# GpSimd's second copy of the block output for the expert stage: its operands, and the semaphores between GpSimd and VectorE around it

A Trainium2 kernel in raw Bass, reviewed for correctness before it was run.

## The reference

~~~python
import numpy as np
import jax
import jax.numpy as jnp
def _softmax(x, axis=-1):
    return jax.nn.softmax(x, axis=axis)
def _gelu(x):
    return jax.nn.gelu(x, approximate=True)
def _silu(x):
    return jax.nn.silu(x)
def _sigmoid(x):
    return jax.nn.sigmoid(x)
def _layernorm(x, axis=-1, eps=1e-05):
    m = jnp.mean(x, axis=axis, keepdims=True)
    v = jnp.var(x, axis=axis, keepdims=True)
    return (x - m) / jnp.sqrt(v + eps)
def _scatter_add(tgt, idx, src, axis=0):
    return tgt.at[idx].add(src)
def _segment_sum(src, seg, n):
    return jax.ops.segment_sum(src, seg, n)
kernel_name = 'mk_vit_tower_cls_d1_tok_img256_r4_590122'
def setup_inputs(seed: int=0):
    np.random.seed(seed)
    _w = jnp.asarray
    def _rec_inputs():
        import jax
        import jax.numpy as jnp
        _rk = jax.random.key(seed)
        x = -0.000202321 + 1.00025 * jax.random.normal(jax.random.fold_in(_rk, 1), (16, 64, 56, 56), jnp.float32)
        cls_tok = 0.02 * jax.random.normal(jax.random.fold_in(_rk, 5), (1, 1, 64), jnp.float32)
        return (x, cls_tok)
    x, cls_tok = _rec_inputs()
    def _L0_tok_setup():
        import jax, jax.numpy as jnp
        import numpy as np
        B, C, H, W = (8, 64, 56, 56)
        K = 3
        def _unfold3x3(x):
            b, c, h, w = x.shape
            xp = jnp.pad(x, ((0, 0), (0, 0), (1, 1), (1, 1)))
            patches = jnp.stack([xp[:, :, i:i + h, j:j + w] for i in range(K) for j in range(K)], axis=2)
            return patches.reshape(b, c * K * K, h * w).transpose(0, 2, 1)
        key = jax.random.key(seed)
        ks = jax.random.split(key, 8)
        d = C * K * K
        s1 = 1.0 / np.sqrt(d)
        s2 = 1.0 / np.sqrt(C)
        return {'x': jax.random.normal(ks[0], (B, C, H, W), jnp.float32), 'W1': jax.random.uniform(ks[1], (d, C), jnp.float32, -s1, s1), 'b1': jax.random.uniform(ks[2], (C,), jnp.float32, -s1, s1), 'W2': jax.random.uniform(ks[3], (C, d), jnp.float32, -s2, s2), 'b2': jax.random.uniform(ks[4], (d,), jnp.float32, -s2, s2), 'W3': jax.random.uniform(ks[5], (d, C), jnp.float32, -s1, s1), 'b3': jax.random.uniform(ks[6], (C,), jnp.float32, -s1, s1)}
    _L0_tok_all = _L0_tok_setup()
    _L0_tok_in = {k: v for k, v in _L0_tok_all.items() if k in ('W1', 'b1', 'W2', 'b2', 'W3', 'b3')}
    del _L0_tok_all
    def _L0_attn_setup():
        import jax, jax.numpy as jnp
        import numpy as np
        EPS_NORM = 1e-06
        EPS_ATTN = 1e-06
        HEADS = 8
        def rmsnorm(x, w):
            ms = jnp.mean(x * x, axis=-1, keepdims=True)
            return w * (x * jax.lax.rsqrt(ms + EPS_NORM))
        def linear_attention(x, w_qkv, w_out, b_out):
            B, N, D = x.shape
            hd = D // HEADS
            qkv = (x @ w_qkv).reshape(B, N, 3, HEADS, hd)
            q, k, v = (qkv[:, :, 0], qkv[:, :, 1], qkv[:, :, 2])
            q = jax.nn.elu(q) + 1.0
            k = jax.nn.elu(k) + 1.0
            kv = jnp.einsum('bnhd,bnhm->bhdm', k, v)
            z = 1.0 / (jnp.einsum('bnhd,bhd->bnh', q, k.sum(axis=1)) + EPS_ATTN)
            out = jnp.einsum('bnhd,bhdm,bnh->bnhm', q, kv, z)
            out = out.reshape(B, N, D)
            return out @ w_out + b_out
        key = jax.random.key(seed)
        ks = jax.random.split(key, 4)
        B, N, D = (16, 2048, 64)
        x = jax.random.normal(ks[0], (B, N, D), dtype=jnp.float32)
        w_norm1 = jnp.ones((D,), dtype=jnp.float32)
        w_qkv = jax.random.normal(ks[1], (D, 3 * D), dtype=jnp.float32) * 0.02
        w_out = jax.random.normal(ks[2], (D, D), dtype=jnp.float32) * 0.02
        b_out = jnp.zeros((D,), dtype=jnp.float32)
        w_norm2 = jnp.ones((D,), dtype=jnp.float32)
        return {'x': x, 'w_norm1': w_norm1, 'w_qkv': w_qkv, 'w_out': w_out, 'b_out': b_out, 'w_norm2': w_norm2}
    _L0_attn_all = _L0_attn_setup()
    _L0_attn_in = {k: v for k, v in _L0_attn_all.items() if k in ('w_norm1', 'w_qkv', 'w_out', 'b_out', 'w_norm2')}
    del _L0_attn_all
    def _L0_ffn_setup():
        import jax, jax.numpy as jnp
        import numpy as np
        E, D, H, TOP_K = (6, 64, 64, 2)
        ROUTER_H = D // 2
        key = jax.random.key(seed)
        ks = jax.random.split(key, 12)
        s = 1.0 / np.sqrt(D)
        sh = 1.0 / np.sqrt(H)
        sr = 1.0 / np.sqrt(ROUTER_H)
        return {'features': jax.random.normal(ks[0], (8, 1024, D), dtype=jnp.float32), 'router_w1': jax.random.uniform(ks[1], (D, ROUTER_H), jnp.float32, -s, s), 'router_b1': jnp.zeros((ROUTER_H,), jnp.float32), 'router_w2': jax.random.uniform(ks[2], (ROUTER_H, E), jnp.float32, -sr, sr), 'router_b2': jnp.zeros((E,), jnp.float32), 'expert_w1': jax.random.uniform(ks[3], (E, D, H), jnp.float32, -s, s), 'expert_b1': jnp.zeros((E, H), jnp.float32), 'expert_w2': jax.random.uniform(ks[4], (E, H, H), jnp.float32, -sh, sh), 'expert_b2': jnp.zeros((E, H), jnp.float32), 'expert_w3': jax.random.uniform(ks[5], (E, H, D), jnp.float32, -sh, sh), 'expert_b3': jnp.zeros((E, D), jnp.float32)}
    _L0_ffn_all = _L0_ffn_setup()
    _L0_ffn_in = {k: v for k, v in _L0_ffn_all.items() if k in ('router_w1', 'router_b1', 'router_w2', 'router_b2', 'expert_w1', 'expert_b1', 'expert_w2', 'expert_b2', 'expert_w3', 'expert_b3')}
    del _L0_ffn_all
    return {'x': x, 'cls_tok': cls_tok, 'L0_tok_W1': _L0_tok_in['W1'], 'L0_tok_b1': _L0_tok_in['b1'], 'L0_tok_W2': _L0_tok_in['W2'], 'L0_tok_b2': _L0_tok_in['b2'], 'L0_tok_W3': _L0_tok_in['W3'], 'L0_tok_b3': _L0_tok_in['b3'], 'L0_attn_w_norm1': _L0_attn_in['w_norm1'], 'L0_attn_w_qkv': _L0_attn_in['w_qkv'], 'L0_attn_w_out': _L0_attn_in['w_out'], 'L0_attn_b_out': _L0_attn_in['b_out'], 'L0_attn_w_norm2': _L0_attn_in['w_norm2'], 'L0_ffn_router_w1': _L0_ffn_in['router_w1'], 'L0_ffn_router_b1': _L0_ffn_in['router_b1'], 'L0_ffn_router_w2': _L0_ffn_in['router_w2'], 'L0_ffn_router_b2': _L0_ffn_in['router_b2'], 'L0_ffn_expert_w1': _L0_ffn_in['expert_w1'], 'L0_ffn_expert_b1': _L0_ffn_in['expert_b1'], 'L0_ffn_expert_w2': _L0_ffn_in['expert_w2'], 'L0_ffn_expert_b2': _L0_ffn_in['expert_b2'], 'L0_ffn_expert_w3': _L0_ffn_in['expert_w3'], 'L0_ffn_expert_b3': _L0_ffn_in['expert_b3']}
def reference(x, cls_tok, L0_tok_W1, L0_tok_b1, L0_tok_W2, L0_tok_b2, L0_tok_W3, L0_tok_b3, L0_attn_w_norm1, L0_attn_w_qkv, L0_attn_w_out, L0_attn_b_out, L0_attn_w_norm2, L0_ffn_router_w1, L0_ffn_router_b1, L0_ffn_router_w2, L0_ffn_router_b2, L0_ffn_expert_w1, L0_ffn_expert_b1, L0_ffn_expert_w2, L0_ffn_expert_b2, L0_ffn_expert_w3, L0_ffn_expert_b3):
    import jax
    import jax.numpy as jnp
    def _L0_tok_ref(x, W1, b1, W2, b2, W3, b3):
        import jax, jax.numpy as jnp
        import numpy as np
        B, C, H, W = (8, 64, 56, 56)
        K = 3
        def _unfold3x3(x):
            b, c, h, w = x.shape
            xp = jnp.pad(x, ((0, 0), (0, 0), (1, 1), (1, 1)))
            patches = jnp.stack([xp[:, :, i:i + h, j:j + w] for i in range(K) for j in range(K)], axis=2)
            return patches.reshape(b, c * K * K, h * w).transpose(0, 2, 1)
        t = _unfold3x3(x)
        h1 = jax.nn.relu(jnp.einsum('bld,dc->blc', t, W1) + b1)
        s = jax.nn.sigmoid(jnp.einsum('blc,cd->bld', h1, W2) + b2)
        out = jnp.einsum('bld,dc->blc', t * s, W3) + b3
        return out
    def _L0_attn_ref(x, w_norm1, w_qkv, w_out, b_out, w_norm2):
        import jax, jax.numpy as jnp
        import numpy as np
        EPS_NORM = 1e-06
        EPS_ATTN = 1e-06
        HEADS = 8
        def rmsnorm(x, w):
            ms = jnp.mean(x * x, axis=-1, keepdims=True)
            return w * (x * jax.lax.rsqrt(ms + EPS_NORM))
        def linear_attention(x, w_qkv, w_out, b_out):
            B, N, D = x.shape
            hd = D // HEADS
            qkv = (x @ w_qkv).reshape(B, N, 3, HEADS, hd)
            q, k, v = (qkv[:, :, 0], qkv[:, :, 1], qkv[:, :, 2])
            q = jax.nn.elu(q) + 1.0
            k = jax.nn.elu(k) + 1.0
            kv = jnp.einsum('bnhd,bnhm->bhdm', k, v)
            z = 1.0 / (jnp.einsum('bnhd,bhd->bnh', q, k.sum(axis=1)) + EPS_ATTN)
            out = jnp.einsum('bnhd,bhdm,bnh->bnhm', q, kv, z)
            out = out.reshape(B, N, D)
            return out @ w_out + b_out
        h = x + linear_attention(rmsnorm(x, w_norm1), w_qkv, w_out, b_out)
        return h + rmsnorm(h, w_norm2)
    def _L0_ffn_ref(features, router_w1, router_b1, router_w2, router_b2, expert_w1, expert_b1, expert_w2, expert_b2, expert_w3, expert_b3):
        import jax, jax.numpy as jnp
        import numpy as np
        E, D, H, TOP_K = (6, 64, 64, 2)
        ROUTER_H = D // 2
        rh = jax.nn.relu(features @ router_w1 + router_b1)
        expert_logits = jax.nn.softmax(rh @ router_w2 + router_b2, axis=-1)
        top_w, top_i = jax.lax.top_k(expert_logits, TOP_K)
        routing_weights = jax.nn.softmax(top_w, axis=-1)
        h1 = jax.nn.relu(jnp.einsum('bsd,edh->bseh', features, expert_w1) + expert_b1)
        h2 = jax.nn.relu(jnp.einsum('bseh,ehf->bsef', h1, expert_w2) + expert_b2)
        expert_out = jnp.einsum('bsef,efo->bseo', h2, expert_w3) + expert_b3
        sel = jnp.take_along_axis(expert_out, top_i[:, :, :, None], axis=2)
        combined = jnp.sum(sel * routing_weights[..., None], axis=2)
        return combined
    h = _L0_tok_ref(x, L0_tok_W1, L0_tok_b1, L0_tok_W2, L0_tok_b2, L0_tok_W3, L0_tok_b3)
    h = jnp.concatenate([jnp.broadcast_to(cls_tok, (h.shape[0], 1, h.shape[2])), h], axis=1)
    h = h + _L0_attn_ref(_layernorm(h, axis=-1), L0_attn_w_norm1, L0_attn_w_qkv, L0_attn_w_out, L0_attn_b_out, L0_attn_w_norm2)
    h = h + _L0_ffn_ref(_layernorm(h, axis=-1), L0_ffn_router_w1, L0_ffn_router_b1, L0_ffn_router_w2, L0_ffn_router_b2, L0_ffn_expert_w1, L0_ffn_expert_b1, L0_ffn_expert_w2, L0_ffn_expert_b2, L0_ffn_expert_w3, L0_ffn_expert_b3)
    return h
_drawn_inputs = setup_inputs
def setup_inputs(seed=0):
    import zlib
    import numpy as np
    out = dict(_drawn_inputs(seed))
    spreads = {'L0_attn_w_norm1': (1.0, 0.6),
     'L0_attn_b_out': (0.0, 0.1),
     'L0_attn_w_norm2': (1.0, 0.2),
     'L0_ffn_router_b1': (0.0, 0.451),
     'L0_ffn_router_b2': (0.0, 0.3),
     'L0_ffn_expert_b1': (0.0, 0.8),
     'L0_ffn_expert_b2': (0.0, 0.65),
     'L0_ffn_expert_b3': (0.0, 0.287)}
    factors = {'cls_tok': 38.438, 'L0_tok_b1': 8.0, 'L0_attn_w_qkv': 8.0, 'L0_attn_w_out': 8.0}
    for name, (base, spread) in spreads.items():
        noise = np.random.default_rng([zlib.crc32(name.encode()), seed]).standard_normal(out[name].shape)
        drawn = base * np.exp(spread * noise) if base else spread * noise
        out[name] = jnp.asarray(drawn.astype(out[name].dtype))
    for name, factor in factors.items():
        out[name] = (out[name] * factor).astype(out[name].dtype)
    return out
~~~

## The kernel before

This version passed the check below.

Parts that the change does not touch are left out, as marked.

~~~python
from contextlib import ExitStack
import numpy as np
import concourse.bass as bass
from concourse import mybir
F32 = mybir.dt.float32
F32R = mybir.dt.float32r
I32 = mybir.dt.int32
ALU = mybir.AluOpType
ACT = mybir.ActivationFunctionType
AX_X = mybir.AxisListType.X
B, C, H, W = 16, 64, 56, 56
HEADS, HD = 8, 8
E, RH = 6, 32
TOKENS = H * W + 1
P = 128
PW = W + 2
ROWS = 8
CHUNKS = H // ROWS
N = ROWS * W
TILE, NT = 112, 4
PAIRS = B // 2
NCLS = PAIRS
UNITS = 9
XC_LEN = 9 * PW + W
XR_LEN = 7 * PW + W
EPS_LN, EPS_RMS, EPS_ATT = 1e-5, 1e-6, 1e-6
OFFSET_PAIRS = [((0, 0), (0, 1)), ((1, 0), (1, 1)), ((2, 0), (2, 1)), ((0, 2), (1, 2))]
LAST_OFFSET = (2, 2)
# ... lines 29 to 41 left out
COLS, PACK_W = columns()
SPLIT_W = COLS["eb3"][1]
def build(nc, xpad, pack, out):
    ctx = ExitStack()
    with ctx:
        def sb(name, shape, dt=F32):
            return ctx.enter_context(nc.sbuf_tensor(name, shape, dt))
        def sem(name):
            return ctx.enter_context(nc.semaphore(name))
# ... lines 51 to 107 left out
        rx_b = sb("rx_b", [TILE, NT * P])
        sum_b = sb("sum_b", [P, N])
        nrm_b = sb("nrm_b", [P, N])
        h3 = sb("h3", [P, N])
        h3_ffn = sb("h3_ffn", [P, N])
        sq_c = sb("sq_c", [P, N])
        xc_b = sb("xc_b", [P, N])
# ... lines 115 to 120 left out
        G = NT * 2
# ... lines 122 to 136 left out
        ps = ctx.enter_context(nc.psum_tensor("ps", [P, 8, 512], F32))
        S0, S1, L0, L1, M0, F5, F6, F7 = range(8)
        KV = (F7, F5)
# ... lines 140 to 155 left out
        (h1_set, h1lo_set, gated_set, xca_set, var_set, rxa_set, hn_set, u_set, eq1_set, qf_set, ek1_set, kf_set,
         kvsum_set, kvm_set, clsden_set, clsatt_set) = (
            sem(n) for n in ("h1_set", "h1lo_set", "gated_set", "xca_set", "var_set", "rxa_set", "hn_set", "u_set",
                             "eq1_set", "qf_set", "ek1_set", "kf_set", "kvsum_set", "kvm_set", "clsden_set",
                             "clsatt_set"))
        (den_set, zed_set, att_set, h2_set, msb_set, rxb_set, nrm_set, h3_set, xcb_set, varb_set, rxc_set, y_set,
         ylo_set, gate_step, gh_set, res_set) = (
            sem(n) for n in ("den_set", "zed_set", "att_set", "h2_set", "msb_set", "rxb_set", "nrm_set", "h3_set",
                             "xcb_set", "varb_set", "rxc_set", "y_set", "ylo_set", "gate_step", "gh_set",
                             "res_set"))
        rstda_set, rmsb_set, rstdb_set, sumb_set, h3f_set = (
            sem(n) for n in ("rstda_set", "rmsb_set", "rstdb_set", "sumb_set", "h3f_set"))
        GATE_STEPS = 24
        SETUP_DVE = 7
# ... lines 170 to 182 left out
        FULL, CLS = (NT, TILE), (1, NCLS)
        block = ctx.enter_context(nc.Block())
        @block.sync
        def _(sp):
# ... lines 187 to 209 left out
            def load_cur(c, t):
                at, before, stored = reg(c * N), reg(t + 0), reg(48 * t + 48)
                sp.wait_ge(h3_set, before)
                sp.wait_ge(attn_done, before)
                sp.wait_ge(ring_stored, stored)
# ... lines 215 to 217 left out
            def store_ring(c, s, t):
                at, now = reg(c * N), reg(s + 1)
                loaded = None if t is None else reg(48 * t)
                if t is not None:
                    sp.wait_ge(cur_loaded, loaded)
                sp.wait_ge(h_set, now)
# ... lines 224 to 237 left out
            def image(i, first=False, a=True):
# ... lines 239 to 243 left out
                store_ring(CHUNKS - 1, s - 1, None if first else t - 1)
                if not first:
                    store_out(i - 2, CHUNKS - 2, t - 2)
                if a:
                    load_x(i, 1, s + 1)
                load_cur(1, t + 1)
                if a:
                    store_ring(0, s, t)
                if not first:
                    store_out(i - 2, CHUNKS - 1, t - 1)
                with sp.Fori(2, CHUNKS) as c:
# ... lines 255 to 276 left out
        def _(pe):
# ... lines 278 to 321 left out
            def center_a(s, geo, h):
                n = geo[0] * geo[1]
                if s is not 0:
                    pe.wait_ge(h_set, s + 1)
                    pe.wait_ge(kvsum_set, s)
# ... lines 327 to 339 left out
            def kv_prod(s, geo, t=None):
                nt, tw = geo
                if t is not None:
                    pe.wait_ge(y_set, t + 1)
                for k in range(nt):
# ... lines 345 to 362 left out
            def attention(t, s, f):
                pe.wait_ge(cur_loaded, 48 * t)
                if f is not None:
                    pe.wait_ge(res_set, f)
                if s is not None:
                    pe.wait_ge(kf_set, 2 * s)
                for k in range(NT):
# ... lines 370 to 373 left out
            def att_channels(t, f):
                pe.wait_ge(att_set, 2 * t + 2)
                if f is not None:
                    pe.wait_ge(outt_set, f)
                to_channels(F6, att, FULL).then_inc(attc_done, 1)
# ... lines 379 to 390 left out
            def center_b(t, geo):
                n = geo[0] * geo[1]
                pe.wait_ge(h3_set, t + 1)
                pe.matmul(bank(M0, n), cst("center"), h3[:, 0:n], start=True, stop=True).then_inc(ctrb_done, 1)
            def var_mean_b(t, geo):
                pe.wait_ge(sqc_set, t + 1)
# ... lines 397 to 400 left out
            def router(t, geo, s):
                n = geo[0] * geo[1]
                if s is not None:
                    pe.wait_ge(kf_set, 2 * s)
                pe.wait_ge(yhi_set, 2 * t + 2)
# ... lines 406 to 451 left out
            def expert_bias(t, geo, tb):
                n = geo[0] * geo[1]
                pe.wait_ge(gatesc_set, t + 1)
                if tb is not None:
                    pe.wait_ge(sqc_set, tb + 1)
                pe.matmul(bank(M0, n), hi_of("eb3")[0:4 * E], gates_c[:, 0:n], start=True, stop=False)
# ... lines 458 to 470 left out
            def step(s, t, f, geo_t=FULL, geo_f=FULL):
                a, b, x = s is not None, t is not None, f is not None
                if a: w1(s)
                if b and geo_t is FULL: attention(t, s, f)
# ... lines 475 to 544 left out
        def _(act):
# ... lines 546 to 585 left out
            def square_b(t, geo):
                n = geo[0] * geo[1]
                act.wait_ge(h2_set, t + 1)
                act.activation(sq_b[:, 0:n], h2[:, 0:n], ACT.Square).then_inc(sqb_set, 1)
            def center_b(t, geo):
                act.wait_ge(ctrb_done, t + 1)
                center_square(M0, xc_b, sq_c, geo, xcb_set, sqc_set)
            def y_hi(t, geo, f):
                n = geo[0] * geo[1]
                act.wait_ge(y_set, t + 1)
                if f is not None:
                    act.wait_ge(fh1_done, E * (f + 1))
                for img in range(2):
                    act.activation(ys[img][half(img), 0:n], y[half(img), 0:n], ACT.Copy).then_inc(yhi_set, 1)
            def router_relu(t, geo):
                n = geo[0] * geo[1]
                act.wait_ge(router_done, t + 1)
                act.activation(rh[:, 0:n], ps[0:2 * RH, F7, 0:n], ACT.Relu,
                               bias=cst("rb1")[0:2 * RH]).then_inc(rh_set, 1)
            def gate_exp(t, geo):
                nt, tw = geo
                w = 2 * nt * E
                act.wait_ge(gate_step, GATE_STEPS * t + 3)
                act.activation(g_exp[0:tw, 0:w], g_shift[0:tw, 0:w], ACT.Exp).then_inc(gexp_set, 1)
            def gate_exp_top(t, geo):
                nt, tw = geo
                act.wait_ge(gate_step, GATE_STEPS * t + 15)
                act.activation(g_ed[0:tw, 0:2 * nt], g_dif[0:tw, 0:2 * nt], ACT.Exp).then_inc(ged_set, 1)
            def gates_copy(t, geo):
                n = geo[0] * geo[1]
                act.wait_ge(gt_done, t + 1)
                act.activation(gates_c[:, 0:n], ps[0:4 * E, F7, 0:n], ACT.Copy).then_inc(gatesc_set, 1)
            def relu1(t, geo, j):
                n = geo[0] * geo[1]
                act.wait_ge(fh1_done, E * t + j + 1)
                act.wait_ge(fh2_done, E * t + j - 1)
                act.activation(f1[j % 2][:, 0:n], bank(S0, n), ACT.Relu,
                               bias=cst("eb1")[:, j // 2:j // 2 + 1]).then_inc(f1_set, 1)
            def relu2(t, geo, j):
                n = geo[0] * geo[1]
                act.wait_ge(fh2_done, E * t + j + 1)
                act.wait_ge(gh_set, E * t + j - 1)
                act.activation(f2[j % 2][:, 0:n], bank(S1, n), ACT.Relu,
                               bias=cst("eb2")[:, j // 2:j // 2 + 1]).then_inc(f2_set, 1)
            def out_copy(t, geo):
                nt, tw = geo
                act.wait_ge(outt_done, t + 1)
                act.wait_ge(out_stored, 32 * t)
                act.activation(out_t[0:tw, 0:nt * P], ps[0:tw, F6, 0:nt * P], ACT.Copy).then_inc(outt_set, 1)
            def step(s, t, f, geo_t=FULL, geo_f=FULL):
                a, b, x = s is not None, t is not None, f is not None
                if a: unfold_hidden(s)
                if x: router_relu(f, geo_f)
                if a: gate_tanh(s, 0); gate_tanh(s, 1)
                if b and geo_t is FULL: att_copy(t)
                if b and geo_t is CLS:
                    act.wait_ge(clsatt_set, PAIRS)
                    act.wait_ge(wo_done, t)
                    act.activation(att_c[:, 0:NCLS], cls_att[:, :], ACT.Copy).then_inc(attc_set, 1)
                if x: gate_exp(f, geo_f)
                if a: gate_tanh(s, 2)
                if b: square_b(t, geo_t)
                if a: gate_tanh(s, 3); gate_tanh(s, 4); gate_tanh(s, 5)
                if x: gate_exp_top(f, geo_f)
                if a: gate_tanh(s, 6); gate_tanh(s, 7)
                if a: gate_tanh(s, 8)
                if x: gates_copy(f, geo_f)
                if b: center_b(t, geo_t)
                if a: unfold_out(s)
                if x: relu1(f, geo_f, 0); relu1(f, geo_f, 1); relu2(f, geo_f, 0)
                if a: center_a(s, FULL)
                if x: relu1(f, geo_f, 2); relu2(f, geo_f, 1)
                if x: relu1(f, geo_f, 3); relu2(f, geo_f, 2)
                if x: relu1(f, geo_f, 4); relu2(f, geo_f, 3)
                if a: exp_q(s, FULL)
                if x: relu1(f, geo_f, 5)
                if a: exp_k(s, FULL)
                if x: relu2(f, geo_f, 4); relu2(f, geo_f, 5)
                if b: y_hi(t, geo_t, f)
                if x: out_copy(f, geo_f)
            act.wait_ge(pack_loaded, 16)
            act.activation(b2_half[:, :], cst("b2"), ACT.Copy, scale=0.5).then_inc(setup_act, 1)
            act.activation(w3_half[:, :], cst("w3"), ACT.Copy, scale=0.5).then_inc(setup_act, 1)
            act.wait_ge(setup_act, 2)
            act.sem_inc(th_set, UNITS)
            act.sem_inc(h1_set, 1)
            act.sem_inc(xcb_set, 1)
            act.sem_inc(h_set, 1)
            for s_ in (attc_set, sqb_set, sqc_set, rh_set, gexp_set, ged_set, gatesc_set, outt_set):
                act.sem_inc(s_, 1)
            act.sem_inc(yhi_set, 2)
            act.sem_inc(f1_set, E)
            act.sem_inc(f2_set, E)
            act.wait_ge(setup_dve, SETUP_DVE)
            center_a(0, CLS)
            exp_q(0, CLS)
            exp_k(0, CLS)
            with act.Fori(0, CHUNKS) as c:
                step(c + 1, None, None)
            step(CHUNKS + 1, 1, None)
            with act.Fori(1, CHUNKS) as c:
                step(c + (CHUNKS + 1), c + 1, c + 0)
            with act.Fori(2, PAIRS) as i:
                with act.Fori(0, CHUNKS) as c:
                    s = i * CHUNKS + c + 1
                    step(s, s - CHUNKS, s - (CHUNKS + 1))
            with act.Fori(0, CHUNKS) as c:
                t = c + ((PAIRS - 1) * CHUNKS + 1)
                step(None, t, t - 1)
            last = PAIRS * CHUNKS
            step(None, last + 1, last, CLS, FULL)
            step(None, None, last + 1, FULL, CLS)
        @block.gpsimd
        def _(pool):
            def power(dst, src, n, tw):
                return pool.tensor_tensor(dst[0:tw, 0:n], src[0:tw, 0:n], exponent[0:tw, 0:n], ALU.pow)
            def rstd_a_(s, geo):
                nt, tw = geo
                pool.wait_ge(var_set, 2 * s + 2)
                power(rstd_a, var_a, 4 * nt, tw).then_inc(rstda_set, 1)
            def sum_b_(t, geo, h):
                n = geo[0] * geo[1]
                pool.wait_ge(h2_set, t + 1)
                pool.wait_ge(h3_set, t)
                pool.tensor_tensor(sum_b[:, 0:n], h[:, 0:n], h2[:, 0:n], ALU.add).then_inc(sumb_set, 1)
            def rms_b_(t, geo):
                nt, tw = geo
                pool.wait_ge(msb_set, t + 1)
                power(rms_b, ms_b, 2 * nt, tw).then_inc(rmsb_set, 1)
            def rstd_b_(t, geo):
                nt, tw = geo
                pool.wait_ge(varb_set, t + 1)
                power(rstd_b, var_b, 2 * nt, tw).then_inc(rstdb_set, 1)
            def keep_h3(f, geo):
                n = geo[0] * geo[1]
                pool.wait_ge(h3_set, f + 1)
                pool.wait_ge(res_set, f)
                pool.tensor_copy(h3_ffn[:, 0:n], h3[:, 0:n]).then_inc(h3f_set, 1)
            def step(s, t, f, geo_t=FULL, geo_f=FULL, h=cur[0]):
                if f is not None:
                    keep_h3(f, geo_f)
                if t is not None:
                    sum_b_(t, geo_t, h)
                    rms_b_(t, geo_t)
                    rstd_b_(t, geo_t)
                if s is not None:
                    rstd_a_(s, FULL)
            pool.wait_ge(setup_dve, SETUP_DVE)
            for s_ in (sumb_set, rmsb_set, rstdb_set, h3f_set):
                pool.sem_inc(s_, 1)
            rstd_a_(0, CLS)
            with pool.Fori(0, CHUNKS) as c:
                step(c + 1, None, None)
            step(CHUNKS + 1, 1, None)
            with pool.Fori(1, CHUNKS) as c:
                step(c + (CHUNKS + 1), c + 1, c + 0)
            with pool.Fori(2, PAIRS) as i:
                with pool.Fori(0, CHUNKS) as c:
                    s = i * CHUNKS + c + 1
                    step(s, s - CHUNKS, s - (CHUNKS + 1))
            with pool.Fori(0, CHUNKS) as c:
                t = c + ((PAIRS - 1) * CHUNKS + 1)
                step(None, t, t - 1)
            last = PAIRS * CHUNKS
            step(None, last + 1, last, CLS, FULL, cls_h)
            step(None, None, last + 1, FULL, CLS)
        @block.vector
        def _(dve):
            def unfold_hidden(s):
                dve.wait_ge(h1_set, s + 1)
                dve.wait_ge(s_done, UNITS * s)
                for img in range(2):
                    dve.tensor_copy(h1s[img][half(img), :], h1[half(img), :]).then_inc(h1hi_set, 1)
                for img in range(2):
                    dve.wait_ge(h1hi_set, 2 * s + 1 + img)
                    dve.tensor_tensor(h1s[img][half(1 - img), :], h1[half(img), :],
                                      h1s[img][half(img), :].bitcast(F32), ALU.subtract).then_inc(h1lo_set, 1)
            def gate_pixels(s, u):
                dve.wait_ge(th_set, UNITS * s + u + 1)
                dve.wait_ge(w3_done, UNITS * s + u - 2)
                dve.scalar_tensor_tensor(as_rows(gated[u % 3][:, :]), as_rows(th[u % 3][:, :]), 1.0, x_view(u),
                                         ALU.add, ALU.mult).then_inc(gated_set, 1)
            def deviations_a(s, geo):
                nt, tw = geo
                n = 2 * nt
                dve.wait_ge(vara_done, s + 1)
                dve.tensor_scalar(var_a[0:tw, 0:n], ps[0:tw, L0, 0:n], EPS_LN, None, ALU.add).then_inc(var_set, 1)
                dve.tensor_scalar(var_a[0:tw, n:2 * n], ps[0:tw, L0, 0:n], 1.0 + EPS_RMS, EPS_LN * EPS_RMS,
                                  ALU.mult, ALU.add).then_inc(var_set, 1)
            def spread_copy(dst, src, nt, tw, done):
                return dve.tensor_copy(dst.rearrange("p (g c) -> p g c", c=C),
                                       src.unsqueeze(2).to_broadcast([tw, 2 * nt, C])).then_inc(done, 1)
            def spread_a(s, geo):
                nt, tw = geo
                dve.wait_ge(rstda_set, s + 1)
                for k in range(2):
                    spread_copy(rx_a[0:tw, k, 0:nt * P], rstd_a[0:tw, 2 * nt * k:2 * nt * (k + 1)], nt, tw, rxa_set)
            def normed_a(s, geo, hn):
                n = geo[0] * geo[1]
                dve.wait_ge(rxa_done, s + 1)
                dve.wait_ge(xca_set, s + 1)
                if s is not 0:
                    dve.wait_ge(ring_stored, 48 * s)
                dve.tensor_tensor(hn[:, 0:n], xc_a[:, 0:n], bank(L1, n), ALU.mult).then_inc(hn_set, 1)
                dve.tensor_tensor(u_a[:, 0:n], xc_a[:, 0:n], bank(L0, n), ALU.mult).then_inc(u_set, 1)
            def elu_q(s, geo, q):
                n = geo[0] * geo[1]
                dve.wait_ge(eq_set, s + 1)
                dve.tensor_scalar(eq1[:, 0:n], eq[:, 0:n], 1.0, None, ALU.min).then_inc(eq1_set, 1)
                dve.wait_ge(eq1_set, s + 1)
                dve.scalar_tensor_tensor(q[:, 0:n], bank(L1, n), 1.0, eq1[:, 0:n], ALU.add, ALU.max).then_inc(qf_set, 1)
            def elu_k(s, geo):
                nt, tw = geo
                dve.wait_ge(ek_set, 2 * s + 2)
                dve.wait_ge(v_set, s + 1)
                dve.tensor_scalar(ek1[0:tw, 0:nt, :], ek[0:tw, 0:nt, :], 1.0, None, ALU.min).then_inc(ek1_set, 1)
                dve.wait_ge(ek1_set, s + 1)
                for b in range((nt + 1) // 2):
                    k = min(2, nt - 2 * b)
                    src = ps[0:tw, KV[b], 0:2 * P * k].rearrange("p (k c) -> p k c", k=k)
                    dve.scalar_tensor_tensor(k_tok[0:tw, 2 * b:2 * b + k, :], src[:, :, 0:P], 1.0,
                                             ek1[0:tw, 2 * b:2 * b + k, :], ALU.add, ALU.max).then_inc(kf_set, 1)
                if nt == 1:
                    dve.sem_inc(kf_set, 1)
            def sum_kv(s):
                dve.wait_ge(kvp_done, s + 1)
                if s is 0:
                    dve.tensor_copy(kv_cls[:, :], bank(L1, P + 2)).then_inc(kvsum_set, 1)
                else:
                    dve.wait_ge(kvsum_set, s)
                    dve.tensor_tensor(kv_sum[:, :], kv_sum[:, :], bank(L1, P + 2), ALU.add).then_inc(kvsum_set, 1)
            def image_end(i, s, t):
                dve.wait_ge(kvsum_set, s)
                if t is not None:
                    dve.wait_ge(attn_done, t)
                    dve.wait_ge(clsatt_set, i)
                lo, _ = COLS["head_mask"]
                dve.tensor_tensor(kv_m[:, 0:P], kv_sum[:, 0:P], packed[:, lo:lo + P], ALU.mult)
                dve.tensor_scalar(kv_m[:, P:], packed[:, lo + P:lo + P + 2 * HEADS], kv_sum[:, P:P + 1], None,
                                  ALU.mult)
                dve.tensor_scalar(k_m[:, :], packed[:, lo:lo + P], kv_sum[:, P:P + 1], None,
                                  ALU.mult).then_inc(kvm_set, 1)
                dve.wait_ge(kvm_set, i + 1)
                dve.tensor_copy(kv_sum[:, :], kv_cls[:, :]).then_inc(clsden_set, 1)
                dve.wait_ge(clsatt_done, i + 1)
                dve.tensor_scalar(cls_den[:, 0:1], ps[:, L1, 1:2], EPS_ATT, None, ALU.add).then_inc(clsden_set, 1)
                dve.wait_ge(clsden_set, 3 * i + 2)
                dve.reciprocal(cls_den[:, 1:2], cls_den[:, 0:1]).then_inc(clsden_set, 1)
                dve.wait_ge(clsden_set, 3 * i + 3)
                dve.tensor_tensor(cls_att[:, bass.ds(i, 1)], cls_den[:, 1:2], ps[:, L1, 0:1],
                                  ALU.mult).then_inc(clsatt_set, 1)
            def attended(t):
                dve.wait_ge(attn_done, t + 1)
                wide = P + 2 * HEADS
                for b in range(2):
                    src = ps[0:TILE, M0 + b, 0:2 * wide].rearrange("p (k c) -> p k c", k=2)
                    dve.tensor_scalar(den[:, 32 * b:32 * b + 32].rearrange("p (k c) -> p k c", k=2),
                                      src[:, :, P:wide], EPS_ATT, None, ALU.add).then_inc(den_set, 1)
                dve.wait_ge(den_set, 2 * t + 2)
                dve.reciprocal(zed[:, :], den[:, :]).then_inc(zed_set, 1)
                dve.wait_ge(zed_set, t + 1)
                for k in range(NT):
                    src = ps[0:TILE, M0 + k // 2, wide * (k % 2):wide * (k % 2) + P]
                    op = dve.tensor_tensor(att[:, k * P:(k + 1) * P].rearrange("p (h c) -> p h c", c=HD),
                                           zed[:, 16 * k:16 * k + 16].unsqueeze(2).to_broadcast([TILE, 16, HD]),
                                           src.rearrange("p (h c) -> p h c", c=HD), ALU.mult)
                    if k % 2 == 1:
                        op.then_inc(att_set, 1)
            def residual(t, geo, hn):
                n = geo[0] * geo[1]
                dve.wait_ge(wo_done, t + 1)
                dve.wait_ge(sumb_set, t)
                dve.scalar_tensor_tensor(h2[:, 0:n], bank(M0, n), cst("bo"), hn[:, 0:n], ALU.add,
                                         ALU.add).then_inc(h2_set, 1)
            def mean_sq_b(t, geo):
                nt, tw = geo
                dve.wait_ge(ms_done, t + 1)
                dve.tensor_scalar(ms_b[0:tw, 0:2 * nt], ps[0:tw, F5, 0:2 * nt], EPS_RMS, None,
                                  ALU.add).then_inc(msb_set, 1)
            def spread_b(t, geo):
                nt, tw = geo
                dve.wait_ge(rmsb_set, t + 1)
                spread_copy(rx_b[0:tw, 0:nt * P], rms_b[0:tw, 0:2 * nt], nt, tw, rxb_set)
            def block_out(t, geo, f):
                n = geo[0] * geo[1]
                dve.wait_ge(rxb_done, t + 1)
                dve.scalar_tensor_tensor(nrm_b[:, 0:n], h2[:, 0:n], cst("norm2"), bank(F5, n), ALU.mult,
                                         ALU.mult).then_inc(nrm_set, 1)
                dve.wait_ge(nrm_set, t + 1)
                dve.wait_ge(sumb_set, t + 1)
                if f is not None:
                    dve.wait_ge(h3f_set, f + 1)
                dve.tensor_tensor(h3[:, 0:n], nrm_b[:, 0:n], sum_b[:, 0:n], ALU.add).then_inc(h3_set, 1)
            def variance_b(t, geo):
                nt, tw = geo
                dve.wait_ge(varb_done, t + 1)
                dve.tensor_scalar(var_b[0:tw, 0:2 * nt], ps[0:tw, F5, 0:2 * nt], EPS_LN, None,
                                  ALU.add).then_inc(varb_set, 1)
            def spread_c(t, geo):
                nt, tw = geo
                dve.wait_ge(rstdb_set, t + 1)
                spread_copy(rx_c[0:tw, 0:nt * P], rstd_b[0:tw, 0:2 * nt], nt, tw, rxc_set)
            def normed_b(t, geo):
                n = geo[0] * geo[1]
                dve.wait_ge(rxc_done, t + 1)
                dve.wait_ge(xcb_set, t + 1)
                dve.tensor_tensor(y[:, 0:n], xc_b[:, 0:n], bank(F5, n), ALU.mult).then_inc(y_set, 1)
            def normed_b_lo(t, geo):
                n = geo[0] * geo[1]
                dve.wait_ge(y_set, t + 1)
                for img in range(2):
                    dve.wait_ge(yhi_set, 2 * t + 1 + img)
                    dve.tensor_tensor(ys[img][half(1 - img), 0:n], y[half(img), 0:n],
                                      ys[img][half(img), 0:n].bitcast(F32), ALU.subtract).then_inc(ylo_set, 1)
            def gates_part(t, geo, part):
                nt, tw = geo
                g, w = 2 * nt, 2 * nt * E
                def flat(x):
                    return x[0:tw, 0:w]
                def grp(x):
                    return x[0:tw, 0:w].rearrange("p (g e) -> p g e", e=E)
                def one(x):
                    return x[0:tw, 0:g]
                def wide(x):
                    return x[0:tw, 0:g].unsqueeze(2).to_broadcast([tw, g, E])
                def after(k):
                    dve.wait_ge(gate_step, GATE_STEPS * t + k)
                if part == 0:
                    dve.wait_ge(logit_done, t + 1)
                    dve.tensor_tensor(flat(g_logit), ps[0:tw, F7, 0:w], cst("rb2")[0:tw, 0:w],
                                      ALU.add).then_inc(gate_step, 1)
                    after(1)
                    dve.tensor_reduce(one(g_max), grp(g_logit), AX_X, ALU.max).then_inc(gate_step, 1)
                    after(2)
                    dve.tensor_tensor(grp(g_shift), grp(g_logit), wide(g_max), ALU.subtract).then_inc(gate_step, 1)
                    return
                if part == 1:
                    dve.wait_ge(gexp_set, t + 1)
                    dve.tensor_reduce(one(g_tot), grp(g_exp), AX_X, ALU.add).then_inc(gate_step, 1)
                    after(4)
                    dve.reciprocal(one(g_inv), one(g_tot)).then_inc(gate_step, 1)
                    after(5)
                    dve.tensor_tensor(grp(g_p), grp(g_exp), wide(g_inv), ALU.mult).then_inc(gate_step, 1)
                    after(6)
                    dve.tensor_reduce(one(g_top), grp(g_p), AX_X, ALU.max).then_inc(gate_step, 1)
                    return
                if part == 2:
                    after(7)
                    dve.tensor_tensor(grp(g_e1), grp(g_p), wide(g_top), ALU.is_equal).then_inc(gate_step, 1)
                    after(8)
                    dve.tensor_tensor(flat(g_w1), flat(g_e1), cst("order")[0:tw, 0:w], ALU.mult).then_inc(gate_step, 1)
                    after(9)
                    dve.tensor_reduce(one(g_i1), grp(g_w1), AX_X, ALU.max).then_inc(gate_step, 1)
                    after(10)
                    dve.tensor_tensor(grp(g_o1), grp(g_w1), wide(g_i1), ALU.is_equal).then_inc(gate_step, 1)
                    after(11)
                    dve.scalar_tensor_tensor(flat(g_rest), flat(g_o1), -4.0, flat(g_p), ALU.mult,
                                             ALU.add).then_inc(gate_step, 1)
                    return
                if part == 3:
                    after(12)
                    dve.tensor_reduce(one(g_top2), grp(g_rest), AX_X, ALU.max).then_inc(gate_step, 1)
                    after(13)
                    dve.tensor_tensor(grp(g_e2), grp(g_rest), wide(g_top2), ALU.is_equal).then_inc(gate_step, 1)
                    dve.tensor_tensor(one(g_dif), one(g_top2), one(g_top), ALU.subtract).then_inc(gate_step, 1)
                    after(14)
                    dve.tensor_tensor(flat(g_w2), flat(g_e2), cst("order")[0:tw, 0:w], ALU.mult).then_inc(gate_step, 1)
                    after(16)
                    dve.tensor_reduce(one(g_i2), grp(g_w2), AX_X, ALU.max).then_inc(gate_step, 1)
                    after(17)
                    dve.tensor_tensor(grp(g_o2), grp(g_w2), wide(g_i2), ALU.is_equal).then_inc(gate_step, 1)
                    return
                dve.wait_ge(ged_set, t + 1)
                dve.tensor_scalar(one(g_one), one(g_ed), 1.0, None, ALU.add).then_inc(gate_step, 1)
                after(19)
                dve.reciprocal(one(g_r1), one(g_one)).then_inc(gate_step, 1)
                after(20)
                dve.tensor_tensor(one(g_r2), one(g_r1), one(g_ed), ALU.mult)
                dve.tensor_tensor(grp(g_a), grp(g_o1), wide(g_r1), ALU.mult).then_inc(gate_step, 1)
                after(21)
                dve.tensor_tensor(grp(g_b), grp(g_o2), wide(g_r2), ALU.mult).then_inc(gate_step, 1)
                after(22)
                dve.tensor_tensor(flat(g_sum), flat(g_a), flat(g_b), ALU.add)
                by_tile = g_sum[0:tw, 0:w].rearrange("p (n e) -> p n e", n=nt)
                dve.tensor_tensor(g_parts[0:tw, 0:nt, 0, :], g_a[0:tw, 0:w].rearrange("p (n e) -> p n e", n=nt),
                                  g_b[0:tw, 0:w].rearrange("p (n e) -> p n e", n=nt), ALU.add).then_inc(gate_step, 1)
                after(23)
                dve.tensor_tensor(g_parts[0:tw, 0:nt, 1, :], by_tile, g_parts[0:tw, 0:nt, 0, :].bitcast(F32),
                                  ALU.subtract).then_inc(gate_step, 1)
            def gate_hidden(t, geo, j):
                n = geo[0] * geo[1]
                dve.wait_ge(f2_set, E * t + j + 1)
                dve.wait_ge(fgb_done, E * t + j + 1)
                dve.wait_ge(fw3_done, E * t + j - 2)
                dve.tensor_tensor(gh[j % 3][:, 0:n], f2[j % 2][:, 0:n], bank(F6, n), ALU.mult).then_inc(gh_set, 1)
            def result(t, geo):
                n = geo[0] * geo[1]
                dve.wait_ge(fw3_done, E * (t + 1))
                dve.wait_ge(outt_done, t)
                dve.wait_ge(h3f_set, t + 1)
                dve.tensor_tensor(res[:, 0:n], h3_ffn[:, 0:n], bank(M0, n), ALU.add).then_inc(res_set, 1)
            def step(s, t, f, geo_t=FULL, geo_f=FULL, hn=cur[1]):
                a, b, x = s is not None, t is not None, f is not None
                if a: unfold_hidden(s)
                if b and geo_t is FULL: attended(t)
                if a: gate_pixels(s, 0)
                if x: gates_part(f, geo_f, 0)
                if a: gate_pixels(s, 1)
                if x: gates_part(f, geo_f, 1)
                if a: gate_pixels(s, 2)
                if b: residual(t, geo_t, hn)
                if x: gates_part(f, geo_f, 2)
                if a: gate_pixels(s, 3)
                if b: mean_sq_b(t, geo_t)
                if x: gates_part(f, geo_f, 3)
                if a: gate_pixels(s, 4); gate_pixels(s, 5)
                if x: gates_part(f, geo_f, 4)
                if a: gate_pixels(s, 6)
                if b: spread_b(t, geo_t)
                if a: gate_pixels(s, 7)
                if b: block_out(t, geo_t, f)
                if a: gate_pixels(s, 8)
                if b: variance_b(t, geo_t)
                if x: gate_hidden(f, geo_f, 0)
                if a: deviations_a(s, FULL)
                if x: gate_hidden(f, geo_f, 1)
                if b: spread_c(t, geo_t)
# ... lines 1013 to 1034 left out
            dve.sem_inc(gated_set, UNITS)
            for s_ in (den_set, den_set, zed_set, att_set, att_set, h2_set, msb_set, rxb_set, nrm_set, h3_set,
                       varb_set, rxc_set, y_set, res_set):
                dve.sem_inc(s_, 1)
# ... lines 1039 to 1070 left out
def kernel(**inputs):
# ... lines 1072 to 1135 left out
    put("order", np.tile(np.arange(E, 0, -1, dtype=f32), (P, 2 * NT)))
    put("rb2", np.tile(a["L0_ffn_router_b2"], (P, 2 * NT)))
    put("cls", np.tile(np.concatenate([a["cls_tok"].reshape(C)] * 2)[:, None], (1, NCLS)))
# ... lines 1139 to 1147 left out
    ap_x = nc.dram_tensor("xpad", xpad.shape, F32, kind="ExternalInput").ap()
    ap_p = nc.dram_tensor("pack", pack.shape, F32, kind="ExternalInput").ap()
    ap_o = nc.dram_tensor("out", (B, TOKENS, C), F32, kind="ExternalOutput").ap()
# ... lines 1151 to 1154 left out
~~~

## The change

GpSimd keeps a private copy of the attention block's output in `h3_ffn` so that the expert stage can add it later, while VectorE moves on to the next chunk's `h3`. This version recomputes the sum from `nrm_b` and `sum_b` instead of copying the finished `h3`, so `keep_h3` no longer waits on `h3_set`. The `h3f_set` wait in `block_out` moves ahead of the write of `nrm_b`, because `nrm_b` is now what GpSimd reads.

~~~diff
--- before.py
+++ after.py
@@ -717,11 +717,12 @@
                 pool.wait_ge(varb_set, t + 1)
                 power(rstd_b, var_b, 2 * nt, tw).then_inc(rstdb_set, 1)
             def keep_h3(f, geo):
                 n = geo[0] * geo[1]
-                pool.wait_ge(h3_set, f + 1)
+                pool.wait_ge(nrm_set, f + 1)
+                pool.wait_ge(sumb_set, f + 1)
                 pool.wait_ge(res_set, f)
-                pool.tensor_copy(h3_ffn[:, 0:n], h3[:, 0:n]).then_inc(h3f_set, 1)
+                pool.tensor_tensor(h3_ffn[:, 0:n], nrm_b[:, 0:n], sum_b[:, 0:n], ALU.add).then_inc(h3f_set, 1)
             def step(s, t, f, geo_t=FULL, geo_f=FULL, h=cur[0]):
                 if f is not None:
                     keep_h3(f, geo_f)
                 if t is not None:
@@ -868,14 +869,14 @@
                 spread_copy(rx_b[0:tw, 0:nt * P], rms_b[0:tw, 0:2 * nt], nt, tw, rxb_set)
             def block_out(t, geo, f):
                 n = geo[0] * geo[1]
                 dve.wait_ge(rxb_done, t + 1)
+                if f is not None:
+                    dve.wait_ge(h3f_set, f + 1)
                 dve.scalar_tensor_tensor(nrm_b[:, 0:n], h2[:, 0:n], cst("norm2"), bank(F5, n), ALU.mult,
                                          ALU.mult).then_inc(nrm_set, 1)
                 dve.wait_ge(nrm_set, t + 1)
                 dve.wait_ge(sumb_set, t + 1)
-                if f is not None:
-                    dve.wait_ge(h3f_set, f + 1)
                 dve.tensor_tensor(h3[:, 0:n], nrm_b[:, 0:n], sum_b[:, 0:n], ALU.add).then_inc(h3_set, 1)
             def variance_b(t, geo):
                 nt, tw = geo
                 dve.wait_ge(varb_done, t + 1)
~~~

## The check

The check is the build for the chip, then a run in the instruction-level simulator with its race detector on. The run must end, and the outputs must be finite and agree with the reference within bounds. The ways it can end:

A. it passes
B. a data race: two accesses to the same memory (SBUF, PSUM or DRAM) that nothing orders, a PSUM bank conflict among them
C. a semaphore race: a wait that different increments can meet, or an increment or clear that is not ordered with a wait and can change what the wait sees
D. deadlock or hang: instructions wait on each other for ever, whether the build finds the cycle, the simulator stops, or the run times out
E. NaN or inf turns up in an output or on the way
F. wrong values: finite, but they differ from the reference by more than the check allows
G. a read of memory that was never written or still holds another tile's data, or an access out of bounds
H. the build refuses the kernel: no space, an operand or instruction that the hardware rules do not allow, or a check of the builder such as low-precision accumulation
I. the chip stops the program with an error

## The review, before the run

**Counts.** `nrm_set`, `sumb_set`, `h3_set`, `h3f_set` and `res_set` each start at 1, and t starts at 1. After `block_out(t)`, `nrm_set` and `h3_set` stand at t+1. After `sum_b_(t)`, `sumb_set` stands at t+1. After `keep_h3(f)`, `h3f_set` stands at f+1. The new waits `nrm_set >= f + 1` and `sumb_set >= f + 1` therefore name chunk f's own operands. Each of these semaphores has one incrementing engine.

**nrm_b.** VectorE writes it; VectorE and now GpSimd read it. The read of chunk f follows `pool.wait_ge(nrm_set, f + 1)`. The overwrite for t = f+1 follows the moved `dve.wait_ge(h3f_set, f + 1)`. Moved, that wait is right. For t=1, f is None and there is no earlier reader.

**h3.** GpSimd no longer reads it. PE's `center_b(t-1)` read is closed by the `varb_done` wait in `variance_b(t-1)`, ahead of `block_out(t)`.

**h3_ffn.** It is written after `res_set >= f`, so `result(f-1)` has finished reading. `result(f)` waits `h3f_set >= f + 1`. Safe.

**sum_b.** This deserves the least trust. GpSimd writes it in `sum_b_`. It was read only by VectorE, and `pool.wait_ge(h3_set, t)` guards that reader before the overwrite. GpSimd's own `keep_h3(f)` now reads it too, and the next GpSimd data instruction is `sum_b_(f+1)`, which overwrites the same bytes.

Take t=2, f=1:
- `keep_h3(1)` reads `sum_b[:, 0:448]` and raises `h3f_set` to 2.
- `sum_b_(2)` waits `h2_set >= 3` and `h3_set >= 2`, then writes `sum_b[:, 0:448]`.
- `h3_set` = 2 comes from `block_out(1)`, which knows nothing of `keep_h3(1)`.
- `h2_set` = 3 comes from `residual(2)`. It runs in VectorE's step before `block_out(2, f=1)`, the first place that waits for `h3f_set >= 2`. `residual` itself waits only `wo_done` and `sumb_set >= 2`.

No semaphore path joins the end of `keep_h3(1)` to the start of `sum_b_(2)`. Only GpSimd program order does. The old body had no such pair, because it read `h3`, which GpSimd never writes.

The GPSIMD Engine Reference of the Trainium skill says completion of one Pool instruction does not hold back the next. It also says each core works through its own partitions in turn, so this elementwise write after read is probably harmless in value on silicon. A detector that orders accesses only through completion semaphores would still report it.

The kernel itself treats such pairs as needing a wait. `image_end` waits `kvm_set` (VectorE's own semaphore) before overwriting `kv_sum`, which VectorE has just read. The new body also waits on GpSimd's own `sumb_set` before its read. A `pool.wait_ge(h3f_set, t)` in `sum_b_` would close the pair; the initial increment to 1 covers t=1.

**Deadlock.** `keep_h3(f)` needs `block_out(f)`, `sum_b_(f)` and `result(f-1)`, all from the previous step. The earlier `h3f_set` wait in `block_out(f+1)` adds no cycle.

**Tail.** `keep_h3(last+1)` uses 8 columns. `block_out` and `sum_b_` for the CLS step write exactly those columns. Nothing overwrites `sum_b` afterwards.

**Numerics, shapes and legality.** It is the same fp32 addition of the same operands, all [128, 448] SBUF tensors. GpSimd touches no PSUM here. Every column read was written in the same chunk. No wait expression of a new kind appears.

The open question is whether the detector accepts program order for a read followed by a write on GpSimd. No line of the kernel closes it, and the kernel's own habit points the other way.

Chances: A 42, B 50, C 2, D 1, E 1, F 2, G 1, H 1, I 0.

Forecast: B.

## The result

The version failed with a data race.

~~~text
RaceCondition: Single-core race (core 0)
WRITE(sum_b) without proper synchronization with prior op READ(sum_b) which is Pool instruction #18, but this WRITE is only synchronized with Pool instructions through #17.
Prior Instruction I-2716 :  PL TensorTensor wait:S[res_set]>=R[Pool_Pool___fori_2706_i_snap_2709] out=[dt.float32@h3_ffn_set:[[448, 128], [1, 448]]] in=[dt.float32@nrm_b_set:[[448, 128], [1, 448]], dt.float32@sum_b_set:[[448, 128], [1, 448]]] op=AluOpType.add  update:S[h3f_set]++1
Current Instruction I-2721 :  PL TensorTensor wait:S[h3_set]>=R[Pool_tmp_2711] out=[dt.float32@sum_b_set:[[448, 128], [1, 448]]] in=[dt.float32@cur_h_set:[[448, 128], [1, 448]], dt.float32@h2_set:[[448, 128], [1, 448]]] op=AluOpType.add  update:S[sumb_set]++1
~~~

## The repair

A later version passed the same check. Against the failing version:

~~~diff
--- before.py
+++ after.py
@@ -720,18 +720,20 @@
                 n = geo[0] * geo[1]
                 pool.wait_ge(nrm_set, f + 1)
                 pool.wait_ge(sumb_set, f + 1)
                 pool.wait_ge(res_set, f)
                 pool.tensor_tensor(h3_ffn[:, 0:n], nrm_b[:, 0:n], sum_b[:, 0:n], ALU.add).then_inc(h3f_set, 1)
             def step(s, t, f, geo_t=FULL, geo_f=FULL, h=cur[0]):
                 if f is not None:
                     keep_h3(f, geo_f)
                 if t is not None:
+                    if f is not None:
+                        pool.wait_ge(h3f_set, f + 1)
                     sum_b_(t, geo_t, h)
                     rms_b_(t, geo_t)
                     rstd_b_(t, geo_t)
                 if s is not None:
                     rstd_a_(s, FULL)
             pool.wait_ge(setup_dve, SETUP_DVE)
             for s_ in (sumb_set, rmsb_set, rstdb_set, h3f_set):
                 pool.sem_inc(s_, 1)
             rstd_a_(0, CLS)
~~~

## Why

**The lines.** The change made `keep_h3` read `sum_b`:

`pool.tensor_tensor(h3_ffn[:, 0:n], nrm_b[:, 0:n], sum_b[:, 0:n], ALU.add).then_inc(h3f_set, 1)`

In `step`, `keep_h3(f, geo_f)` is followed directly by `sum_b_(t, geo_t, h)`, which overwrites the same `sum_b[:, 0:n]`. Its waits were left as they were: `pool.wait_ge(h2_set, t + 1)` and `pool.wait_ge(h3_set, t)`. They were sufficient before, because VectorE's addition in `block_out` was the only reader of `sum_b`.

**Why neither wait covers the new reader.** In every step that has both, t = f + 1.

- `h3_set` starts at 1 and reaches t = f + 1 when `block_out(f)` has written `h3`. That event can come before `keep_h3(f)` runs and does not depend on it.
- `h2_set` reaches t + 1 when `residual(t)` has run. `residual(t)` waits only for `wo_done` and `sumb_set >= t`. It stands in VectorE's step before `block_out(t, geo_t, f)`, which holds the first wait for `h3f_set >= f + 1`.
- PE's `attention` waits for `res_set >= f`, which `result(f - 1)` raises. `result(f - 1)` waits for `h3f_set >= f`, the value left by `keep_h3(f - 1)`. This path stops one chunk short.

So only program order on GpSimd stands between the read in `keep_h3(f)` and the write in `sum_b_(f + 1)`. The tool says this: the WRITE is "only synchronized with Pool instructions through #17" and the READ is #18. The prior instruction updates `S[h3f_set]++1`, and the current one waits on `S[h3_set]`, so the signal that was raised is not the one awaited.

In the old body the copy read `h3`, which GpSimd never writes, so no such pair existed.

**The repair.** Two lines do it, placed before `sum_b_`:

`if f is not None:`
`pool.wait_ge(h3f_set, f + 1)`

`h3f_set` starts at 1 and `keep_h3(1)` raises it to 2, so f + 1 is exactly the completion of this step's `keep_h3`. GpSimd is the only engine that increments it. With f None there is no reader to wait for. The wait cannot deadlock: the instruction it waits for stands earlier on the same queue and needs nothing that GpSimd issues later. The repair has no other lines.

It is a cure, because it adds the missing edge from the read's completion to the write. The passing run also shows that the rest of the change stands, including the `h3f_set` wait moved ahead of the `nrm_b` write. The review's `pool.wait_ge(h3f_set, t)` inside `sum_b_` asks for the same value wherever f is present; that form was not run.

**Not settled.** The message does not say what its Pool numbering counts, so neither the trip nor the identity of #17 can be fixed from it. The run stopped at this race, so the failing version's output values are not known.

## On a chip

Probably only the checker objects. The Trainium skill's GPSIMD Engine Reference says each core starts the next Pool instruction once it has finished its own share of the previous one, and here both instructions touch the same partitions elementwise, so each core would read its part of `sum_b` before overwriting it. This is an inference from that page and the code; nothing was run on a chip.

## The review in hindsight

The review was right in both letter and cause. The deciding step was to list the readers of `sum_b` again after the change and notice that GpSimd had become one, with its own overwrite next in line. It then took t=2, f=1 and traced both waits of `sum_b_` to their producers. `h3_set` = 2 comes from `block_out(1)`. `h2_set` = 3 comes from `residual(2)`, which precedes the first wait on `h3f_set`. The tool named the same two instructions.

Its remaining doubt was whether the detector accepts GpSimd program order for a read followed by a write. It left that open, but leaned on the kernel's own habit: `image_end` waits for `kvm_set` before overwriting `kv_sum`, which the same engine has just read. That was fair evidence but not proof, and the 42 left on A shows it. The missing wait it proposed asks for the same semaphore value as the one that later passed.

## What to carry to other kernels

When an operation is rewritten to read different buffers, list every later writer of each new operand, including writers on the same engine, and look for a wait that covers the new read. Moving the guard for one operand, as was done here for `nrm_b`, need not cover the other; here it did not cover `sum_b`. The race detector did not accept program order between a GpSimd read and the next GpSimd write of the same bytes. Here a wait on the reader's own completion semaphore, with its initial value counted in, closed the pair.
